# A change to a kernel

A Trainium2 kernel in Tile. Each change is traced through the code before it is run; then its result is given, and at the end why.

## The inputs

The reference program's inputs, by name, type and shape:

~~~text
x: float32 [6250, 256]
src: int32 [100000]
dst: int32 [100000]
edge_attr_32: float32 [100000, 32]
L0_gnn_gamma: float32 [256]
L0_gnn_beta: float32 [256]
L0_gnn_W_l: float32 [256, 256]
L0_gnn_b_l: float32 [256]
L0_gnn_W_r: float32 [256, 256]
L1_gnn_Wq: float32 [256, 256]
L1_gnn_bq: float32 [256]
L1_gnn_Wk: float32 [256, 256]
L1_gnn_bk: float32 [256]
L1_gnn_Wv: float32 [256, 256]
L1_gnn_bv: float32 [256]
L1_gnn_Wo: float32 [256, 256]
L1_gnn_bo: float32 [256]
L2_gnn_W0: float32 [256, 256]
L2_gnn_a_src0: float32 [4, 64]
L2_gnn_a_dst0: float32 [4, 64]
L2_gnn_b0: float32 [256]
L2_gnn_W1: float32 [256, 256]
L2_gnn_a_src1: float32 [4, 64]
L2_gnn_a_dst1: float32 [4, 64]
L2_gnn_b1: float32 [256]
L3_gnn_W_l: float32 [256, 256]
L3_gnn_b_l: float32 [256]
L3_gnn_W_r: float32 [256, 256]
L3_gnn_W_ln: float32 [256, 256]
~~~

## The kernel

This version passes the check below.

~~~python
from contextlib import ExitStack
import concourse.bass as bass
import concourse.tile as tile
from concourse import mybir
from concourse._compat import with_exitstack
F32 = mybir.dt.float32
I32 = mybir.dt.int32
AF = mybir.ActivationFunctionType
ALU = mybir.AluOpType
AX = mybir.AxisListType
ENG = mybir.EngineType
P = 128
EPS = 1e-5
LOW = -3.0e38
def broadcast_rows(v, n):
    return bass.AP(tensor=v.tensor, offset=v.offset, ap=[[0, P], [1, n]])
@with_exitstack
def gnn_stack_kernel(ctx: ExitStack, tc: tile.TileContext, ins, out):
    nc = tc.nc
    x_in = ins["x"]
    N, D = x_in.shape
    (E,) = ins["src"].shape
    assert D == 2 * P
    NB = -(-N // P)
    LAST = N - (NB - 1) * P
    EP = max(p for p in range(1, P + 1) if E % p == 0)
    EC = E // EP
    NCH = (E + NB * (P - 1)) // P
    DK = D // P
    const = ctx.enter_context(tc.tile_pool(name="const", bufs=1))
    dram = ctx.enter_context(tc.tile_pool(name="dram", bufs=1, space=bass.MemoryType.DRAM))
    diff = const.tile([P, P], F32, name="diff")
    nc.gpsimd.iota(diff, pattern=[[1, P]], base=0, channel_multiplier=-1, allow_small_or_imprecise_dtypes=True)
    iota = const.tile([P, P], F32, name="iota")
    nc.gpsimd.iota(iota, pattern=[[1, P]], base=0, channel_multiplier=0, allow_small_or_imprecise_dtypes=True)
    ident = const.tile([P, P], F32, name="ident")
    nc.vector.tensor_scalar(ident, diff, 0.0, None, op0=ALU.is_equal)
    ones = const.tile([P, P], F32, name="ones")
    nc.vector.memset(ones, 1.0)
    low = const.tile([P, 1], F32, name="low")
    nc.vector.memset(low, LOW)
    zero_row = const.tile([1, 2 * D], F32, name="zero_row")
    nc.vector.memset(zero_row, 0.0)
    x_sb = const.tile([P, NB, D], F32, name="x_sb")
    nc.vector.memset(x_sb[:, NB - 1, :], 0.0)
    nc.sync.dma_start(out=x_sb[:, : NB - 1, :], in_=x_in[: (NB - 1) * P, :].rearrange("(b p) d -> p b d", p=P))
    nc.sync.dma_start(out=x_sb[:LAST, NB - 1, :], in_=x_in[(NB - 1) * P :, :])
    stats = const.tile([P, NB, 2], F32, name="stats")
    rstd = const.tile([P, NB, 1], F32, name="rstd")
    rdeg = const.tile([P, NB, 1], F32, name="rdeg")
    def take_stats(pool, b):
        bn = pool.tile([P, nc.vector.BN_STATS_DIM], F32, name="bn")
        nc.vector.bn_stats(bn, x_sb[:, b, :])
        nc.vector.bn_aggr(stats[:, b, :], bn)
    def finish_stats(pool):
        v = pool.tile([P, NB, 1], F32, name="ln_v")
        t = pool.tile([P, NB, 1], F32, name="ln_t")
        nc.vector.tensor_scalar(v, stats[:, :, 1:2], EPS, None, op0=ALU.add)
        nc.scalar.activation(t, v, AF.Sqrt)
        nc.vector.reciprocal(rstd, t)
        nc.vector.tensor_mul(t, rstd, rstd)
        nc.vector.tensor_mul(t, t, v)
        nc.vector.tensor_scalar(t, t, -0.5, 1.5, op0=ALU.mult, op1=ALU.add)
        nc.vector.tensor_mul(rstd, rstd, t)
    def normalise(o, b):
        nc.vector.tensor_scalar(
            o, x_sb[:, b, :], stats[:, b, 0:1], rstd[:, b, :], op0=ALU.subtract, op1=ALU.mult
        )
    def load_weight(pool, w, name):
        t = pool.tile([P, DK, D], F32, name=name)
        nc.sync.dma_start(out=t, in_=w.rearrange("(k p) n -> p k n", p=P))
        return t
    def load_row(pool, v, name):
        t = pool.tile([P, D], F32, name=name)
        if len(v.shape) == 2:
            v = v.rearrange("h c -> (h c)")
        nc.sync.dma_start(out=t, in_=broadcast_rows(v, D))
        return t
    def transposed(work, psum, a, name="aT"):
        pt = psum.tile([P, DK, P], F32, name="pt")
        for k in range(DK):
            nc.tensor.transpose(pt[:, k, :], a[:, k * P : (k + 1) * P], ident)
        aT = work.tile([P, DK, P], F32, name=name)
        nc.scalar.copy(aT, pt)
        return aT
    def product(ps, pairs):
        n = len(pairs) * DK
        i = 0
        for aT, w in pairs:
            for k in range(DK):
                nc.tensor.matmul(ps, aT[:, k, :], w[:, k, :], start=(i == 0), stop=(i == n - 1))
                i += 1
    def sort_edges(key, other, name):
        table = dram.tile([P * NCH, 2], I32, name=f"edges_{name}")
        blocks = dram.tile([1, NCH], I32, name=f"blocks_{name}")
        with tc.tile_pool(name=f"sort_{name}", bufs=1) as pool, tc.tile_pool(
            name=f"sortw_{name}", bufs=2
        ) as work, tc.tile_pool(name=f"sortp_{name}", bufs=1, space=bass.MemoryType.PSUM) as psum:
            pad = pool.tile([P, NCH, 2], I32, name="pad")
            nc.gpsimd.memset(pad[:, :, 0:1], NB * P)
            nc.gpsimd.memset(pad[:, :, 1:2].bitcast(F32), -1.0)
            nc.sync.dma_start(out=table.rearrange("(p c) t -> p (c t)", p=P), in_=pad.rearrange("p c t -> p (c t)"))
            k_i = pool.tile([EP, EC], I32, name="k_i")
            o_i = pool.tile([EP, EC], I32, name="o_i")
            nc.sync.dma_start(out=k_i, in_=key.rearrange("(p c) -> p c", p=EP))
            nc.sync.dma_start(out=o_i, in_=other.rearrange("(p c) -> p c", p=EP))
            t_i = pool.tile([EP, EC], I32, name="t_i")
            blk = pool.tile([EP, EC], F32, name="blk")
            entry = pool.tile([EP, EC, 2], I32, name="entry")
            nc.vector.tensor_single_scalar(t_i, k_i, 7, op=ALU.arith_shift_right)
            nc.vector.tensor_copy(blk, t_i)
            nc.vector.tensor_single_scalar(t_i, k_i, P - 1, op=ALU.bitwise_and)
            nc.vector.tensor_copy(entry[:, :, 1].bitcast(F32), t_i)
            nc.vector.tensor_copy(entry[:, :, 0], o_i)
            cnt = pool.tile([EP, NB], F32, name="cnt")
            for b in range(NB):
                hot = work.tile([EP, EC], F32, name="hot")
                nc.vector.tensor_scalar(
                    hot, blk, float(b), None, op0=ALU.is_equal, op1=ALU.add, accum_out=cnt[:, b : b + 1]
                )
            before = pool.tile([P, P], F32, name="before")
            nc.vector.tensor_scalar(before, diff, 0.0, None, op0=ALU.is_gt)
            upto = pool.tile([P, P], F32, name="upto")
            nc.vector.tensor_scalar(upto, diff, 0.0, None, op0=ALU.is_ge)
            p_off = psum.tile([EP, NB], F32, name="p_off")
            nc.tensor.matmul(p_off, before[:EP, :EP], cnt, start=True, stop=True)
            p_tot = psum.tile([P, NB], F32, name="p_tot")
            nc.tensor.matmul(p_tot, ones[:EP, :], cnt, start=True, stop=True)
            p_col = psum.tile([NB, 1], F32, name="p_col")
            nc.tensor.matmul(p_col, cnt, ones[:EP, 0:1], start=True, stop=True)
            def chunks_of(total, shape, tag):
                i = pool.tile(shape, I32, name=f"{tag}_i")
                f = pool.tile(shape, F32, name=f"{tag}_f")
                nc.vector.tensor_scalar(i, total, float(P - 1), None, op0=ALU.add)
                nc.vector.tensor_single_scalar(i, i, 7, op=ALU.arith_shift_right)
                nc.vector.tensor_copy(f, i)
                return f
            row = chunks_of(p_tot, [P, NB], "row")
            upto_row = pool.tile([P, NB], F32, name="upto_row")
            zeros = pool.tile([P, NB], F32, name="zeros")
            nc.vector.memset(zeros, 0.0)
            nc.vector.tensor_tensor_scan(upto_row, row, zeros, 0.0, ALU.add, ALU.add)
            first = pool.tile([P, NB], F32, name="first")
            nc.vector.tensor_sub(first, upto_row, row)
            nc.vector.tensor_scalar(first, first, float(P), -1.0, op0=ALU.mult, op1=ALU.add)
            nc.vector.tensor_add(first[:EP, :], first[:EP, :], p_off)
            col = chunks_of(p_col, [NB, 1], "col")
            p_end = psum.tile([NB, 1], F32, name="p_end")
            nc.tensor.matmul(p_end, upto[:NB, :NB], col, start=True, stop=True)
            end = pool.tile([NB, 1], F32, name="end")
            nc.vector.tensor_copy(end, p_end)
            chunk_id = pool.tile([NB, NCH], F32, name="chunk_id")
            nc.gpsimd.iota(
                chunk_id, pattern=[[1, NCH]], base=0, channel_multiplier=0, allow_small_or_imprecise_dtypes=True
            )
            nc.vector.tensor_scalar(chunk_id, chunk_id, end, None, op0=ALU.is_ge)
            blocks_sb = pool.tile([1, NCH], I32, name="blocks_sb")
            for c0 in range(0, NCH, 512):
                c1 = min(NCH, c0 + 512)
                p_blk = psum.tile([1, 512], F32, name="p_blk")
                nc.tensor.matmul(p_blk[:, : c1 - c0], ones[:NB, 0:1], chunk_id[:, c0:c1], start=True, stop=True)
                nc.vector.tensor_scalar(
                    blocks_sb[:, c0:c1], p_blk[:, : c1 - c0], float(NB - 1), None, op0=ALU.min
                )
            nc.sync.dma_start(out=blocks, in_=blocks_sb)
            place = pool.tile([EP, EC], F32, name="place")
            nc.vector.memset(place, 0.0)
            zrow = pool.tile([EP, EC], F32, name="zrow")
            nc.vector.memset(zrow, 0.0)
            for b in range(NB):
                hot_i = work.tile([EP, EC], I32, name="hot_i")
                nc.vector.tensor_scalar(hot_i, blk, float(b), None, op0=ALU.is_equal)
                run = work.tile([EP, EC], F32, name="run")
                nc.vector.tensor_tensor_scan(run, hot_i, zrow, first[:EP, b : b + 1], ALU.add, ALU.add)
                nc.vector.copy_predicated(place, hot_i, run)
            place_i = pool.tile([EP, EC], I32, name="place_i")
            nc.vector.tensor_copy(place_i, place)
            at = pool.tile([EP, EC], I32, name="at")
            nc.vector.tensor_single_scalar(t_i, place_i, P - 1, op=ALU.bitwise_and)
            nc.vector.tensor_single_scalar(place_i, place_i, 7, op=ALU.arith_shift_right)
            nc.vector.scalar_tensor_tensor(at, t_i, float(NCH), place_i, op0=ALU.mult, op1=ALU.add)
            for c in range(EC):
                s = nc.gpsimd.indirect_dma_start(
                    out=table[:, :],
                    out_offset=bass.IndirectOffsetOnAxis(ap=at[:, c : c + 1], axis=0),
                    in_=entry[:, c, :],
                    in_offset=None,
                )
                tc.declare_no_dep(s.ins, group=f"scatter_{name}", reason="each edge has a row of its own")
                tc.add_to_no_dep_group(f"scatter_{name}", s.ins)
        return table, blocks
    def node_table(width, name):
        table = dram.tile([NB * P + 1, width], F32, name=name)
        nc.sync.dma_start(out=table[NB * P :, :], in_=zero_row[:, :width])
        return table
    def load_edges(pool, edges):
        table, blocks = edges
        entry = pool.tile([P, NCH, 2], I32, name="entry")
        nc.sync.dma_start(out=entry.rearrange("p c t -> p (c t)"), in_=table.rearrange("(p c) t -> p (c t)", p=P))
        blk = pool.tile([1, NCH], I32, name="blk")
        nc.sync.dma_start(out=blk, in_=blocks)
        return entry, blk
    def block_of(blk, c, engines):
        return nc.values_load(
            blk[0:1, c : c + 1],
            engines=engines,
            min_val=0,
            max_val=NB - 1,
            skip_runtime_bounds_check_because="a count of blocks, clamped to the last one on the chip",
        )
    def gather(pool, table, entry, c, width):
        g = pool.tile([P, width], F32, name="g")
        nc.gpsimd.indirect_dma_start(
            out=g[:, :],
            out_offset=None,
            in_=table[:, :],
            in_offset=bass.IndirectOffsetOnAxis(ap=entry[:, c, 0:1], axis=0),
        )
        return g
    def one_hot(pool, entry, c):
        st = pool.tile([P, P], F32, name="st")
        nc.vector.tensor_scalar(st, iota, entry[:, c, 1:2].bitcast(F32), None, op0=ALU.is_equal)
        return st
    def mean_pass(name, entry, blk, table, acc, degree):
        W = D + 1 if degree else D
        with tc.tile_pool(name=f"{name}_g", bufs=8) as gp, tc.tile_pool(name=f"{name}_w", bufs=4) as wp, tc.tile_pool(
            name=f"{name}_p", bufs=4, space=bass.MemoryType.PSUM
        ) as psum:
            for c in range(NCH):
                g = gather(gp, table, entry, c, D)
                st = one_hot(wp, entry, c)
                ps = psum.tile([P, W], F32, name="ps")
                nc.tensor.matmul(ps[:, :D], st, g, start=True, stop=True)
                if degree:
                    nc.tensor.matmul(ps[:, D:], st, ones[:, 0:1], start=True, stop=True)
                b = block_of(blk, c, (ENG.DVE,))
                a = acc[:, bass.ds(b, 1), :].rearrange("p a d -> p (a d)")
                nc.vector.tensor_add(a, a, ps)
    def attention_pass(name, entry, blk, table, acc, top, H, width, score, per_node, value):
        C = D // H
        Q = per_node.shape[-1]
        deep = 2 if H * P * 4 > nc.PSUM_BANK_SIZE_BYTES else 3
        with tc.tile_pool(name=f"{name}_g", bufs=8) as gp, tc.tile_pool(name=f"{name}_w", bufs=2) as wp, tc.tile_pool(
            name=f"{name}_s", bufs=5
        ) as sp, tc.tile_pool(name=f"{name}_p", bufs=deep, space=bass.MemoryType.PSUM) as psum, tc.tile_pool(
            name=f"{name}_pm", bufs=2, space=bass.MemoryType.PSUM
        ) as psum_m:
            live = {}
            def fetch(c):
                g = gather(gp, table, entry, c, width)
                st = one_hot(sp, entry, c)
                bank = psum.tile([P, 512], F32, name="bank")
                nc.tensor.transpose(bank[:, :P], st, ident)
                s_ne = sp.tile([P, P], F32, name="s_ne")
                nc.scalar.copy(s_ne, bank[:, :P])
                off = wp.tile([P, P], F32, name="off")
                nc.scalar.activation(off, st, AF.Identity, bias=low, scale=-LOW)
                b = block_of(blk, c, (ENG.DVE, ENG.PE))
                live[c] = dict(g=g, st=st, s_ne=s_ne, off=off, b=b, p_q=bank[:, P : P + Q])
            def scores(c):
                v = live[c]
                nc.tensor.matmul(
                    v["p_q"], v["s_ne"], per_node[:, bass.ds(v["b"], 1), :].rearrange("p a q -> p (a q)"),
                    start=True, stop=True,
                )
                v["s"] = score(sp, v["g"], v["p_q"])
            def maxima(c):
                v = live[c]
                masked = wp.tile([P, H, P], F32, name="masked")
                p_m = psum_m.tile([P, H, P], F32, name="p_m")
                for h in range(H):
                    nc.scalar.activation(masked[:, h, :], v["off"], AF.Identity, bias=v["s"][:, h : h + 1])
                    nc.tensor.transpose(p_m[:, h, :], masked[:, h, :], ident)
                m = sp.tile([P, H], F32, name="m")
                nc.vector.tensor_reduce(m, p_m, AX.X, ALU.max)
                t = top[:, bass.ds(v["b"], 1), :].rearrange("p a h -> p (a h)")
                nc.vector.tensor_max(m, m, t)
                fade = sp.tile([P, H], F32, name="fade")
                nc.vector.tensor_sub(fade, t, m)
                nc.vector.tensor_copy(t, m)
                nc.scalar.activation(fade, fade, AF.Exp)
                v["m"], v["fade"] = m, fade
            def weights(c):
                v = live[c]
                bank = psum.tile([P, 512], F32, name="bank_o")
                p_t = bank[:, D + H : D + 2 * H]
                nc.tensor.matmul(p_t, v["s_ne"], v["m"], start=True, stop=True)
                d = sp.tile([P, H, 1], F32, name="d")
                nc.vector.tensor_sub(d.rearrange("p h o -> p (h o)"), v["s"], p_t)
                msg = wp.tile([P, H, C + 1], F32, name="msg")
                nc.scalar.activation(msg[:, :, C:], d, AF.Exp)
                v["msg"], v["p_o"] = msg, bank[:, : D + H]
            def sums(c):
                v = live.pop(c)
                msg = v["msg"]
                nc.vector.tensor_mul(msg[:, :, :C], value(v["g"]), msg[:, :, C:].to_broadcast([P, H, C]))
                nc.tensor.matmul(v["p_o"], v["st"], msg.rearrange("p h c -> p (h c)"), start=True, stop=True)
                a = acc[:, bass.ds(v["b"], 1), :, :].rearrange("p a h c -> p (a h) c")
                old = wp.tile([P, H, C + 1], F32, name="old")
                nc.vector.tensor_mul(old, a, v["fade"][:, :, None].to_broadcast([P, H, C + 1]))
                nc.vector.tensor_add(a, old, v["p_o"].rearrange("p (h c) -> p h c", h=H))
            steps = [fetch, scores, maxima, weights, sums]
            for c in range(NCH + len(steps) - 1):
                for i, step in enumerate(steps):
                    if 0 <= c - i < NCH:
                        step(c - i)
    by_dst = sort_edges(ins["dst"], ins["src"], "dst")
    h_table = node_table(D, "h_table")
    with tc.tile_pool(name="l0", bufs=1) as pool, tc.tile_pool(name="l0w", bufs=3) as work, tc.tile_pool(
        name="l0p", bufs=2, space=bass.MemoryType.PSUM
    ) as psum:
        gamma = load_row(pool, ins["L0_gnn_gamma"], "gamma")
        beta = load_row(pool, ins["L0_gnn_beta"], "beta")
        for b in range(NB):
            take_stats(work, b)
        finish_stats(pool)
        for b in range(NB):
            h = work.tile([P, D], F32, name="h")
            normalise(h, b)
            nc.vector.tensor_mul(h, h, gamma)
            nc.vector.tensor_add(h, h, beta)
            nc.scalar.activation(h, h, AF.Relu)
            nc.sync.dma_start(out=h_table[b * P : (b + 1) * P, :], in_=h)
        acc = pool.tile([P, NB, D + 1], F32, name="acc")
        nc.vector.memset(acc, 0.0)
        entry, blk = load_edges(pool, by_dst)
        mean_pass("l0e", entry, blk, h_table, acc, True)
        w_l = load_weight(pool, ins["L0_gnn_W_l"], "w_l")
        w_r = load_weight(pool, ins["L0_gnn_W_r"], "w_r")
        b_l = load_row(pool, ins["L0_gnn_b_l"], "b_l")
        nc.vector.tensor_scalar(rdeg, acc[:, :, D:], 1.0, None, op0=ALU.max)
        nc.vector.reciprocal(rdeg, rdeg)
        for b in range(NB):
            h = work.tile([P, D], F32, name="h")
            nc.sync.dma_start(out=h, in_=h_table[b * P : (b + 1) * P, :])
            agg = work.tile([P, D], F32, name="agg")
            nc.vector.tensor_scalar(agg, acc[:, b, :D], rdeg[:, b, :], None, op0=ALU.mult)
            aT = transposed(work, psum, agg)
            hT = transposed(work, psum, h, "hT")
            ps = psum.tile([P, D], F32, name="ps")
            product(ps, [(aT, w_l), (hT, w_r)])
            o = work.tile([P, D], F32, name="o")
            nc.vector.tensor_add(o, ps, b_l)
            nc.vector.tensor_add(x_sb[:, b, :], x_sb[:, b, :], o)
            take_stats(work, b)
        finish_stats(pool)
        for b in range(NB):
            normalise(x_sb[:, b, :], b)
    by_src = sort_edges(ins["src"], ins["dst"], "src")
    H1 = 8
    C1 = D // H1
    kv_table = node_table(2 * D, "kv_table")
    with tc.tile_pool(name="l1", bufs=1) as pool:
        q_sb = pool.tile([P, NB, D], F32, name="q_sb")
        with tc.tile_pool(name="l1a", bufs=1) as wpool, tc.tile_pool(name="l1aw", bufs=2) as work, tc.tile_pool(
            name="l1ap", bufs=2, space=bass.MemoryType.PSUM
        ) as psum:
            w = {k: load_weight(wpool, ins[f"L1_gnn_W{k}"], f"w_{k}") for k in "qkv"}
            bias = {k: load_row(wpool, ins[f"L1_gnn_b{k}"], f"b_{k}") for k in "qkv"}
            for b in range(NB):
                xT = transposed(work, psum, x_sb[:, b, :])
                kv = work.tile([P, 2, D], F32, name="kv")
                for k, o in (("q", q_sb[:, b, :]), ("k", kv[:, 0, :]), ("v", kv[:, 1, :])):
                    ps = psum.tile([P, D], F32, name=f"ps_{k}")
                    product(ps, [(xT, w[k])])
                    nc.vector.tensor_add(o, ps, bias[k])
                nc.scalar.mul(q_sb[:, b, :], q_sb[:, b, :], C1**-0.5)
                nc.sync.dma_start(out=kv_table[b * P : (b + 1) * P, :], in_=kv.rearrange("p a d -> p (a d)"))
        acc = pool.tile([P, NB, H1, C1 + 1], F32, name="acc")
        nc.vector.memset(acc, 0.0)
        top = pool.tile([P, NB, H1], F32, name="top")
        nc.vector.memset(top, LOW)
        entry, blk = load_edges(pool, by_src)
        def score1(sp, g, p_q):
            prod = sp.tile([P, H1, C1], F32, name="prod")
            nc.vector.tensor_mul(
                prod, g[:, :D].rearrange("p (h c) -> p h c", h=H1), p_q.rearrange("p (h c) -> p h c", h=H1)
            )
            s = sp.tile([P, H1], F32, name="s")
            nc.vector.tensor_reduce(s, prod, AX.X, ALU.add)
            return s
        attention_pass(
            "l1e", entry, blk, kv_table, acc, top, H1, 2 * D, score1, q_sb,
            lambda g: g[:, D:].rearrange("p (h c) -> p h c", h=H1),
        )
        with tc.tile_pool(name="l1b", bufs=1) as wpool, tc.tile_pool(name="l1bw", bufs=3) as work, tc.tile_pool(
            name="l1bp", bufs=2, space=bass.MemoryType.PSUM
        ) as psum:
            w_o = load_weight(wpool, ins["L1_gnn_Wo"], "w_o")
            b_o = load_row(wpool, ins["L1_gnn_bo"], "b_o")
            for b in range(NB):
                rden = work.tile([P, H1, 1], F32, name="rden")
                nc.vector.tensor_scalar(rden, acc[:, b, :, C1:], 1e-30, None, op0=ALU.max)
                nc.vector.reciprocal(rden, rden)
                a = work.tile([P, H1, C1], F32, name="a")
                nc.vector.tensor_mul(a, acc[:, b, :, :C1], rden.to_broadcast([P, H1, C1]))
                aT = transposed(work, psum, a.rearrange("p h c -> p (h c)"))
                ps = psum.tile([P, D], F32, name="ps")
                product(ps, [(aT, w_o)])
                o = work.tile([P, D], F32, name="o")
                nc.vector.tensor_add(o, ps, b_o)
                nc.vector.tensor_add(x_sb[:, b, :], x_sb[:, b, :], o)
                take_stats(work, b)
            finish_stats(wpool)
            for b in range(NB):
                normalise(x_sb[:, b, :], b)
    H2 = 4
    C2 = D // H2
    with tc.tile_pool(name="l2", bufs=1) as pool:
        acc = pool.tile([P, NB, H2, C2 + 1], F32, name="acc")
        top = pool.tile([P, NB, H2], F32, name="top")
        a_dst = pool.tile([P, NB, H2], F32, name="a_dst")
        a_src = pool.tile([P, NB, H2], F32, name="a_src")
        entry, blk = load_edges(pool, by_dst)
        def normalised(work, b, bias):
            rden = work.tile([P, H2, 1], F32, name="rden")
            nc.vector.reciprocal(rden, acc[:, b, :, C2:])
            g = work.tile([P, H2, C2], F32, name="gat")
            nc.vector.tensor_mul(g, acc[:, b, :, :C2], rden.to_broadcast([P, H2, C2]))
            g = g.rearrange("p h c -> p (h c)")
            nc.vector.tensor_add(g, g, bias)
            nc.scalar.activation(g, g, AF.Gelu)
            return g
        def leaky(pool_, s, name):
            r = pool_.tile(list(s.shape), F32, name=name)
            nc.vector.scalar_tensor_tensor(r, s, 0.2, s, op0=ALU.mult, op1=ALU.max)
            return r
        def score2(sp, g, p_q):
            e = sp.tile([P, H2], F32, name="e")
            nc.vector.tensor_add(e, g[:, D:], p_q)
            return leaky(sp, e, "s")
        for i in range(2):
            hs_table = node_table(D + H2, f"hs_table{i}")
            with tc.tile_pool(name=f"l2{i}a", bufs=1) as wpool, tc.tile_pool(name=f"l2{i}w", bufs=3) as work, tc.tile_pool(
                name=f"l2{i}p", bufs=2, space=bass.MemoryType.PSUM
            ) as psum:
                w = load_weight(wpool, ins[f"L2_gnn_W{i}"], "w")
                v_src = load_row(wpool, ins[f"L2_gnn_a_src{i}"], "v_src")
                v_dst = load_row(wpool, ins[f"L2_gnn_a_dst{i}"], "v_dst")
                b0 = load_row(wpool, ins["L2_gnn_b0"], "b0") if i else None
                for b in range(NB):
                    aT = transposed(work, psum, normalised(work, b, b0) if i else x_sb[:, b, :])
                    ps = psum.tile([P, D], F32, name="ps")
                    product(ps, [(aT, w)])
                    hs = work.tile([P, D + H2], F32, name="hs")
                    nc.scalar.copy(hs[:, :D], ps)
                    nc.scalar.copy(acc[:, b, :, :C2], ps.rearrange("p (h c) -> p h c", h=H2))
                    for v, o in ((v_src, a_src[:, b, :]), (v_dst, a_dst[:, b, :])):
                        t = work.tile([P, H2, C2], F32, name="t")
                        nc.vector.tensor_mul(t.rearrange("p h c -> p (h c)"), hs[:, :D], v)
                        nc.vector.tensor_reduce(o, t, AX.X, ALU.add)
                    nc.vector.tensor_copy(hs[:, D:], a_src[:, b, :])
                    nc.sync.dma_start(out=hs_table[b * P : (b + 1) * P, :], in_=hs)
                nc.vector.memset(acc[:, :, :, C2:], 1.0)
                nc.vector.tensor_add(a_src, a_src, a_dst)
                nc.vector.scalar_tensor_tensor(
                    top.rearrange("p b h -> p (b h)"), a_src.rearrange("p b h -> p (b h)"), 0.2,
                    a_src.rearrange("p b h -> p (b h)"), op0=ALU.mult, op1=ALU.max,
                )
            attention_pass(
                f"l2{i}e", entry, blk, hs_table, acc, top, H2, D + H2, score2, a_dst,
                lambda g: g[:, :D].rearrange("p (h c) -> p h c", h=H2),
            )
        with tc.tile_pool(name="l2b", bufs=1) as wpool, tc.tile_pool(name="l2bw", bufs=3) as work:
            b1 = load_row(wpool, ins["L2_gnn_b1"], "b1")
            for b in range(NB):
                g = normalised(work, b, b1)
                nc.vector.tensor_add(x_sb[:, b, :], x_sb[:, b, :], g)
                take_stats(work, b)
            finish_stats(wpool)
            for b in range(NB):
                normalise(x_sb[:, b, :], b)
    x_table = node_table(D, "x_table")
    nc.sync.dma_start(out=x_table[: NB * P, :].rearrange("(b p) d -> p b d", p=P), in_=x_sb)
    with tc.tile_pool(name="l3", bufs=1) as pool, tc.tile_pool(name="l3w", bufs=3) as work, tc.tile_pool(
        name="l3p", bufs=1, space=bass.MemoryType.PSUM
    ) as psum:
        acc = pool.tile([P, NB, D], F32, name="acc")
        nc.vector.memset(acc, 0.0)
        entry, blk = load_edges(pool, by_dst)
        mean_pass("l3e", entry, blk, x_table, acc, False)
        w_l = load_weight(pool, ins["L3_gnn_W_l"], "w_l")
        w_r = load_weight(pool, ins["L3_gnn_W_r"], "w_r")
        w_ln = load_weight(pool, ins["L3_gnn_W_ln"], "w_ln")
        b_l = load_row(pool, ins["L3_gnn_b_l"], "b_l")
        for b in range(NB):
            agg = work.tile([P, D], F32, name="agg")
            nc.vector.tensor_scalar(agg, acc[:, b, :], rdeg[:, b, :], None, op0=ALU.mult)
            aT = transposed(work, psum, agg)
            xT = transposed(work, psum, x_sb[:, b, :], "xT")
            ps = psum.tile([P, D], F32, name="ps")
            product(ps, [(aT, w_l), (xT, w_r)])
            s = work.tile([P, D], F32, name="s")
            nc.vector.tensor_add(s, ps, b_l)
            nc.scalar.activation(s, s, AF.Relu)
            sT = transposed(work, psum, s, "sT")
            ps2 = psum.tile([P, D], F32, name="ps2")
            product(ps2, [(sT, w_ln)])
            o = work.tile([P, D], F32, name="o")
            nc.vector.tensor_add(o, ps2, x_sb[:, b, :])
            nc.vector.scalar_tensor_tensor(x_sb[:, b, :], o, 0.0, x_sb[:, b, :], op0=ALU.max, op1=ALU.add)
            take_stats(work, b)
        finish_stats(pool)
        for b in range(NB):
            o = work.tile([P, D], F32, name="o")
            normalise(o, b)
            n = P if b < NB - 1 else LAST
            nc.sync.dma_start(out=out[b * P : b * P + n, :], in_=o[:n, :])
_TRANSPOSED = ("L0_gnn_W_l", "L0_gnn_W_r", "L3_gnn_W_l", "L3_gnn_W_r", "L3_gnn_W_ln")
def kernel(**inputs):
    import numpy as np
    import concourse.bacc as bacc
    from concourse.bass_utils import run_bass_kernel_spmd
    nc = bacc.Bacc("TRN2", target_bir_lowering=False, num_devices=1)
    arrays, args = {}, {}
    for name, a in inputs.items():
        if name == "edge_attr_32":
            continue
        a = np.asarray(a)
        a = np.ascontiguousarray(a.T if name in _TRANSPOSED else a)
        arrays[f"in_{name}"] = a
        args[name] = nc.dram_tensor(f"in_{name}", a.shape, mybir.dt.from_np(a.dtype), kind="ExternalInput").ap()
    out = nc.dram_tensor("out_x", inputs["x"].shape, F32, kind="ExternalOutput").ap()
    with tile.TileContext(nc) as tc:
        gnn_stack_kernel(tc, args, out)
    r = run_bass_kernel_spmd(nc, [arrays], core_ids=[0])
    return r.results[0]["out_x"]
~~~

## The check

Each version is built for the chip and then run in the instruction-level simulator with its race detector on. The run must end, and the outputs must be finite and agree with the reference within bounds. A version can fail by a data race, a semaphore race, a deadlock, NaN or inf, wrong values, a read of memory that it has not written, or a refusal by the build. The simulator fills memory that was never written with NaN and refuses most reads of bytes that still belong to an earlier tile. Tile gives a tile its slot at its first write; tiles of one tag take their slots in the order in which the code first writes them, while other ready work may be reordered; a deadlock over slots is found when the kernel is built.

## Change 1, to the kernel above

~~~diff
--- before.py
+++ after.py
@@ -10,6 +10,7 @@
 AX = mybir.AxisListType
 ENG = mybir.EngineType
 P = 128
+GROUP = 4
 EPS = 1e-5
 LOW = -3.0e38
 def broadcast_rows(v, n):
@@ -200,14 +201,15 @@
         blk = pool.tile([1, NCH], I32, name="blk")
         nc.sync.dma_start(out=blk, in_=blocks)
         return entry, blk
-    def block_of(blk, c, engines):
-        return nc.values_load(
-            blk[0:1, c : c + 1],
+    def blocks_of(blk, c, engines):
+        _, got = nc.values_load_multi_w_load_instructions(
+            blk[0:1, c : min(c + GROUP, NCH)],
             engines=engines,
             min_val=0,
             max_val=NB - 1,
             skip_runtime_bounds_check_because="a count of blocks, clamped to the last one on the chip",
         )
+        return got
     def gather(pool, table, entry, c, width):
         g = pool.tile([P, width], F32, name="g")
         nc.gpsimd.indirect_dma_start(
@@ -233,14 +235,16 @@
                 nc.tensor.matmul(ps[:, :D], st, g, start=True, stop=True)
                 if degree:
                     nc.tensor.matmul(ps[:, D:], st, ones[:, 0:1], start=True, stop=True)
-                b = block_of(blk, c, (ENG.DVE,))
+                if c % GROUP == 0:
+                    at = blocks_of(blk, c, (ENG.DVE,))
+                b = at[c % GROUP]
                 a = acc[:, bass.ds(b, 1), :].rearrange("p a d -> p (a d)")
                 nc.vector.tensor_add(a, a, ps)
     def attention_pass(name, entry, blk, table, acc, top, H, width, score, per_node, value):
         C = D // H
         Q = per_node.shape[-1]
         deep = 2 if H * P * 4 > nc.PSUM_BANK_SIZE_BYTES else 3
-        with tc.tile_pool(name=f"{name}_g", bufs=8) as gp, tc.tile_pool(name=f"{name}_w", bufs=2) as wp, tc.tile_pool(
+        with ExitStack() as ctx2, tc.tile_pool(name=f"{name}_g", bufs=8) as gp, tc.tile_pool(name=f"{name}_w", bufs=2) as wp, tc.tile_pool(
             name=f"{name}_s", bufs=5
         ) as sp, tc.tile_pool(name=f"{name}_p", bufs=deep, space=bass.MemoryType.PSUM) as psum, tc.tile_pool(
             name=f"{name}_pm", bufs=2, space=bass.MemoryType.PSUM
@@ -253,9 +257,11 @@
                 nc.tensor.transpose(bank[:, :P], st, ident)
                 s_ne = sp.tile([P, P], F32, name="s_ne")
                 nc.scalar.copy(s_ne, bank[:, :P])
-                off = wp.tile([P, P], F32, name="off")
+                off = sp.tile([P, P], F32, name="off")
                 nc.scalar.activation(off, st, AF.Identity, bias=low, scale=-LOW)
-                b = block_of(blk, c, (ENG.DVE, ENG.PE))
+                if c % GROUP == 0:
+                    live["at"] = blocks_of(blk, c, (ENG.DVE, ENG.PE))
+                b = live["at"][c % GROUP]
                 live[c] = dict(g=g, st=st, s_ne=s_ne, off=off, b=b, p_q=bank[:, P : P + Q])
             def scores(c):
                 v = live[c]
@@ -290,20 +296,23 @@
                 msg = wp.tile([P, H, C + 1], F32, name="msg")
                 nc.scalar.activation(msg[:, :, C:], d, AF.Exp)
                 v["msg"], v["p_o"] = msg, bank[:, : D + H]
-            def sums(c):
-                v = live.pop(c)
+            def products(c):
+                v = live[c]
                 msg = v["msg"]
                 nc.vector.tensor_mul(msg[:, :, :C], value(v["g"]), msg[:, :, C:].to_broadcast([P, H, C]))
                 nc.tensor.matmul(v["p_o"], v["st"], msg.rearrange("p h c -> p (h c)"), start=True, stop=True)
+            def sums(c):
+                v = live.pop(c)
                 a = acc[:, bass.ds(v["b"], 1), :, :].rearrange("p a h c -> p (a h) c")
                 old = wp.tile([P, H, C + 1], F32, name="old")
                 nc.vector.tensor_mul(old, a, v["fade"][:, :, None].to_broadcast([P, H, C + 1]))
                 nc.vector.tensor_add(a, old, v["p_o"].rearrange("p (h c) -> p h c", h=H))
-            steps = [fetch, scores, maxima, weights, sums]
-            for c in range(NCH + len(steps) - 1):
-                for i, step in enumerate(steps):
-                    if 0 <= c - i < NCH:
-                        step(c - i)
+            steps = ((fetch, 0), (scores, 1), (maxima, 2), (weights, 3), (products, 3), (sums, 4))
+            ctx2.enter_context(tc.manual_schedule())
+            for c in range(NCH + 4):
+                for step, lag in steps:
+                    if 0 <= c - lag < NCH:
+                        step(c - lag)
     by_dst = sort_edges(ins["dst"], ins["src"], "dst")
     h_table = node_table(D, "h_table")
     with tc.tile_pool(name="l0", bufs=1) as pool, tc.tile_pool(name="l0w", bufs=3) as work, tc.tile_pool(
~~~

### Trace

1. The diff, in order.
 - `GROUP = 4`: a Python constant.
 - `block_of` becomes `blocks_of`: it reads `blk[0:1, c : min(c + GROUP, NCH)]`, up to four int32 values, into registers and returns a list.
 - `mean_pass`: a load when `c % GROUP == 0`, on DVE; `b = at[c % GROUP]`.
 - `attention_pass` header: `ExitStack() as ctx2` before the pools.
 - `fetch`: tag `off` moves from `wp` (2 slots) to `sp` (5); the group load goes to DVE and PE, held in `live["at"]`.
 - `sums` is split: `products` takes the `msg` multiply and the `p_o` matmul, `sums` keeps the `acc` update.
 - `steps` carries lags 0, 1, 2, 3, 3, 4; `tc.manual_schedule()` is entered before the loop.

2. Group indices. For c = 0 the slice is 0:4 and indices 0 to 3 serve chunks 0 to 3. At c = 4 the slice is 4:8. In a middle trip, c = 9, the list was loaded at 8 and index 1 names column 9. At the tail, with NCH = 4k + 1, the slice is one column and only index 0 is asked for; with NCH = 4k + 3, indices 0 to 2. No index passes the list, assuming one value per column in the second returned object. That return shape is in a builder body not printed. The bytes of `blk` are all written by `nc.sync.dma_start(out=blk, in_=blocks)` before the pass.

3. Does a later group overwrite a register still wanted? In `attention_pass` the chunk's value is stored as `b=b` in `live[c]`, so rebinding `live["at"]` changes no earlier chunk's Python value. Chunk 3 uses it on DVE in `sums(3)` at trip 7; group 4..7 is loaded at trip 4, so two groups, eight values, coexist on DVE. Group 8..11 is loaded at trip 8, after `sums(3)` in the code. On PE the last use of chunk 3's value is `scores(3)` at trip 4, after the load at trip 4, so five, briefly. The old code held five on DVE. Register allocation belongs to the layer above the assembler; how many registers it has is not stated. Eight is a modest rise, and the verdict cannot rest on a limit not shown.

4. Keys of `live`: the string `"at"` stands beside integer keys. `live.pop(c)` uses integers and nothing iterates over `live`. `products` uses `live[c]`, not `pop`, so `sums(c)` one trip later still finds the entry. Closed.

5. With the order fixed as written, can a first write wait for a release that comes later in the same order? Trip t runs `fetch(t)`, `scores(t-1)`, `maxima(t-2)`, `weights(t-3)`, `products(t-3)`, `sums(t-4)`. PSUM first, at H = 8.
 - `deep`: 8·128·4 = 4096 > 2048, so 2.
 - `bank`: `fetch(t)` needs the slot of chunk t-2, whose last reader is `score` in `scores(t-2)` at trip t-1. Earlier, so free. Concretely, `fetch(2)` reuses `bank` 0, read last at trip 1.
 - `bank_o`: `weights(t-3)` needs the slot of chunk t-5, last read by `nc.vector.tensor_add(a, old, v["p_o"]...)` in `sums(t-5)` at trip t-1. Free. Trip 5: `weights(2)` takes `bank_o` 0, which `sums(0)` read at trip 4.
 - `p_m`: written and read inside `maxima`. Free.
 For H = 4, `deep` is 3, looser. No forward wait in PSUM. The bank count is unchanged: 2 + 2 + 2·2 = 8 at H = 8, and 3 + 3 + 2 = 8 at H = 4.

6. The SBUF tags in the same order.
 - `g`, 8 slots: from trip c to `products(c)` at c+3, four live.
 - `st`, 5 slots: trip c to c+3, four live.
 - `s_ne`: to `weights(c)` at c+3, four live.
 - `off`: written at trip c, last read in `maxima(c)` at c+2, three live at the moment of `fetch(c+2)`. Two slots in `wp` would have made `fetch(2)` wait for `maxima(0)`, which stands later in trip 2. The move to `sp` gives five, so this cycle is absent.
 - `s`: written at c+1, read to c+3, three live. `m`: c+2 to c+3, two. `fade`: c+2 to `sums(c)` at c+4, three. `prod`, `e`, `d`: within a step.
 - `wp`, 2 slots: `masked` within `maxima`; `msg` written in `weights(c)` and read last in `products(c)` of the same trip; `old` within `sums`.
 Every slot wanted is released by an instruction earlier in the code. The drain trips, NCH to NCH+3, only remove writers; `sums(NCH-1)` runs at trip NCH+3, the last of `range(NCH + 4)`.

7. `off` grows by three slots of 512 bytes, 1536 bytes. The total is not formed here.

8. Does the split change PSUM content? In `weights`, `p_t` occupies columns D+H to D+2H, and `products` writes columns 0 to D+H of the same bank with `start=True`. The Trainium skill's PSUM page says such a start clears written bits over the bank but not data, and each of these is a complete one-matmul group, so no partial sum is lost. Could the PE write meet DVE's read of `p_t` in that bank? The matmul reads `msg`, whose last column comes from `Exp` of `d`, and `d` is that read's output; the data chain orders them. In `bank`, the `p_q` matmul reads `s_ne`, written by ScalarE's copy out of the same bank, so that pair is ordered too. Closed by the data chain.

9. Numerics. `maxima(c)` updates `top` in chunk order and `sums(c)` updates `acc` in chunk order, each with its own `fade`. `products` touches neither `top` nor `acc`, so running it one trip earlier leaves the recurrence unchanged.

10. Exit order. `ctx2` is the first item of the `with`, so it closes last: the pools end while the manual schedule is still in force. Does a pool's end then need a later instruction? All accessors of its tiles stand in the loop above, so releases placed at the end follow them. How `manual_schedule` treats pool ends is not printed; it is the residual uncertainty, with the return shape in step 2.

11. Does fixed order lose semaphores? The hunk alters scheduling only; no tile use is marked free of dependency. In `mean_pass` no manual order is entered, and the four values are consumed by DVE, the engine that loaded them.

12. Weighing. No fault was met. The riskiest access is the first write of `bank_o` at depth 2 in trip t under a fixed order, closed by `sums(t-5)` standing in trip t-1; `off` is next, closed by five slots in `sp`. Register pressure and the context's exit order remain unseen. The forecast is a pass.

Verdict before the run: it passes the check (chance of passing: 77 in 100).

### Result

The version passed the check.

## Why change 1 passed

A near version deadlocked:

~~~text
DeadlockException: Deadlock detected!
Tile off_18750 (needed by I-18751, InstActivation from kernel.py::261) is waiting for a slot of tag 'off' (without tag= or offset=, a tile's tag is its name) of pool 'l1e_w' (bufs=2); all of that tag's slots are held by off_18711, off_18733.
Tile g_19054 (needed by I-19057, InstDMACopy from kernel.py::215) is waiting for a slot of tag 'g' (without tag= or offset=, a tile's tag is its name) of pool 'l1e_g' (bufs=8); all of that tag's slots are held by g_18701, g_18723, g_18740, g_18782, g_18832, g_18895, g_18948, g_19001.
If the tiles on a line above must be live at the same time, raise bufs= for their tag or give some of them another tag.
[cut]
~~~

From that version to this one:

~~~diff
--- before.py
+++ after.py
@@ -226,5 +226,5 @@
     def mean_pass(name, entry, blk, table, acc, degree):
         W = D + 1 if degree else D
-        with ExitStack() as ctx2, tc.tile_pool(name=f"{name}_g", bufs=8) as gp, tc.tile_pool(name=f"{name}_w", bufs=4) as wp, tc.tile_pool(
+        with tc.tile_pool(name=f"{name}_g", bufs=8) as gp, tc.tile_pool(name=f"{name}_w", bufs=4) as wp, tc.tile_pool(
             name=f"{name}_p", bufs=4, space=bass.MemoryType.PSUM
         ) as psum:
@@ -258,5 +258,5 @@
                 s_ne = sp.tile([P, P], F32, name="s_ne")
                 nc.scalar.copy(s_ne, bank[:, :P])
-                off = wp.tile([P, P], F32, name="off")
+                off = sp.tile([P, P], F32, name="off")
                 nc.scalar.activation(off, st, AF.Identity, bias=low, scale=-LOW)
                 if c % GROUP == 0:
~~~

The deciding place is `off` under `tc.manual_schedule()`. `fetch(c)` writes it and `maxima(c)`, two trips later, reads it last. Within a trip `fetch` comes first, so `fetch(2)` writes a third `off` before `maxima(0)` reads the first. Three must be live. `off = sp.tile([P, P], F32, name="off")` gives five slots.

The near version kept `off` in `wp`, whose pool has `bufs=2`. Its message says so: `off_18750` waits for tag 'off' of pool 'l1e_w' (bufs=2), with `off_18711` and `off_18733` holding both slots. The instruction that would free one stands later in the fixed order, so the wait cannot end. The line for `g_19054` is likely a consequence: eight gathers went ahead and their last readers, in `products`, never ran.

The other tags fit: `g` has four live of eight, `st` and `s_ne` four of five, and `bank_o` two of two, freed by `sums(t-5)` in trip t-1.

The parent used two `off` slots with the same `fetch` before `maxima`, but without the manual schedule; reordering of ready work likely protected it. The deciding rule, a slot freed only by its last accessor, with the order kept as written, is read from the code and the message; the body of `manual_schedule` is not printed. The near deadlock was found at build, so nothing reached a chip.

The trace in hindsight. The forecast was right. Step 6 decided it: it counted three live `off` tiles at `fetch(c+2)` and named the exact cycle that two slots would make, which is what the near version's message shows. 

The return shape in step 2, register pressure in step 3 and the exit order in step 10 rested on builder lines not printed; the pass settles them for the checker. Step 5 took "the order fixed as written" from the name `manual_schedule`; the near version's message supports that reading.

To carry over. When a software-pipelined loop is put under a fixed instruction order, count for each tag the tiles live at the moment of the next first write, with the writer's place before or after the last reader in the same trip, and compare with `bufs`.
